# A change to a kernel

A Trainium2 kernel in Tile for eight cores. Each change is traced through the code before it is run; then its result is given, and at the end why.

## The inputs

From the reference program:

~~~python
kernel_name = 'mk_prb_d2_jaxref_r4_85ad11'
~~~

The reference program's inputs, by name, type and shape, before any split over the cores:

~~~text
L0_attn_encodings: bfloat16 [8, 1024, 256]
L0_attn_attn_W: bfloat16 [256, 768]
L0_attn_attn_b: bfloat16 [768]
L0_attn_out_W: bfloat16 [256, 256]
L0_attn_out_b: bfloat16 [256]
L0_ffn_router_w: bfloat16 [256, 8]
L0_ffn_router_b: bfloat16 [8]
L0_ffn_expert_w: bfloat16 [8, 256, 256]
L0_ffn_expert_b: bfloat16 [8, 256]
L1_attn_W1: bfloat16 [512, 256]
L1_attn_b1: bfloat16 [512]
L1_attn_W2: bfloat16 [256, 512]
L1_attn_b2: bfloat16 [256]
L1_attn_Wq: bfloat16 [256, 256]
L1_attn_Wk: bfloat16 [256, 256]
L1_attn_Wv: bfloat16 [256, 256]
L1_attn_Wo: bfloat16 [256, 256]
L1_ffn_W_exp: bfloat16 [256, 1024]
L1_ffn_b_exp: bfloat16 [1024]
L1_ffn_up_weights: bfloat16 [10, 512, 2, 2]
L1_ffn_up_bias: bfloat16 [1024]
L1_ffn_down_weights: bfloat16 [10, 512, 2, 2]
L1_ffn_W_con: bfloat16 [1024, 256]
L1_ffn_b_con: bfloat16 [256]
L1_ffn_down_bias: bfloat16 [256]
~~~

## The kernel

This version passes the check below. Parts that the changes do not touch are left out, as marked.

~~~python
import numpy as np
import concourse.bass as bass
import concourse.tile as tile
from concourse import mybir
F32 = mybir.dt.float32
F16 = mybir.dt.float16
BF16 = mybir.dt.bfloat16
I32 = mybir.dt.int32
ALU = mybir.AluOpType
ACT = mybir.ActivationFunctionType
AX = mybir.AxisListType
SHIFT = 50.0
EPS6 = 1e-6
RG = [list(range(8))]
def input_shard_spec():
    ax = ("core_a", "core_b", "hbm")
    return {
        "L0_attn_encodings": (ax, None, None),
        "L1_ffn_W_exp": (ax, None),
        "L1_ffn_W_con": (None, ax),
    }
def kernel(tc, ins, outs):
    nc = tc.nc
    V, S, G, PE, SP = nc.vector, nc.scalar, nc.gpsimd, nc.tensor, nc.sync
    out = outs[0]
    NOSYNC = mybir.DependencyInfo(mybir.DependencyClass.NoSync, mybir.DependencyReason.DATA)
    pid = SP.partition_id()
    cst = tc.alloc_tile_pool(name="cst", bufs=1)
    wk = tc.alloc_tile_pool(name="wk", bufs=2)
    ps = tc.alloc_tile_pool(name="ps", bufs=1, space=bass.MemoryType.PSUM)
    dram = tc.alloc_tile_pool(name="dram", bufs=1, space=bass.MemoryType.DRAM)
    def ctile(shape, dt, name):
        return cst.tile(shape, dt, name=name, tag=name)
    def stile(shape, dt, name, tag, bufs=1):
        return cst.tile(shape, dt, name=name, tag=tag, bufs=bufs)
    def wtile(shape, dt, tag, bufs=2):
        return wk.tile(shape, dt, name=tag, tag=tag, bufs=bufs)
    def sbank():
        return ps.tile([128, 2, 512], F32, name="S", tag="S", bufs=3)
    def obank():
        return ps.tile([128, 16, 17], F32, name="O", tag="O", bufs=1)
    def mbank(shape=(128, 512), dt=F32):
        return ps.tile(list(shape), dt, name="m", tag="m", bufs=1)
    last = {}
    def after(inst, prev):
        tc.add_manual_dep(inst.ins, prev.ins.name, NOSYNC, reason="order")
    def mm(key, o, lhsT, rhs, start, stop, **kw):
        i = PE.matmul(o, lhsT, rhs, start=start, stop=stop, skip_group_check=True, **kw)
        if key is not None:
            if key in last:
                after(i, last[key])
            last[key] = i
        return i
    def tp(key, o, in_, ident):
        i = PE.transpose(o, in_, ident)
        if key in last:
            after(i, last[key])
        last[key] = i
        return i
# ... lines 60 to 92 left out
    for nm in ("up", "down"):
        bw[nm] = ctile([128, 7, 4], BF16, "bw" + nm)
        bh[nm] = ctile([128, 3, 4, 4], BF16, "bh" + nm)
    def loads_a():
        SP.dma_start(Wr[:], ins["L0_ffn_router_w"][:, :].rearrange("(k p) n -> p k n", p=128))
        SP.dma_start(rbrow[0:1, :], ins["L0_ffn_router_b"][None, :])
        SP.dma_start(eb[0:8, :], ins["L0_ffn_expert_b"][:, :])
        SP.dma_start(eb[32:33, :], ins["L0_attn_out_b"][None, :])
        for e in range(0, 8, 2):
            SP.dma_start(eW[:, e:e + 2], ins["L0_ffn_expert_w"][e:e + 2].rearrange("e (k p) n -> p e k n", p=128))
        SP.dma_start(oW[:], ins["L0_attn_out_W"][:, :].rearrange("(k p) n -> p k n", p=128))
    def loads_b():
        SP.dma_start(W1n[:], ins["L1_attn_W1"][:, :].rearrange("(k p) n -> p k n", p=128))
        SP.dma_start(b1n[:], ins["L1_attn_b1"][:].rearrange("(b p) -> p b", p=128))
        SP.dma_start(W2n[:], ins["L1_attn_W2"][:, :].rearrange("(k p) n -> p k n", p=128))
    def load_w(nm):
        Wn[nm] = stile([128, 2, 256], BF16, nm + "n", "stg", 3)
        SP.dma_start(Wn[nm][:], ins["L1_attn_" + nm][:, :].rearrange("(k p) n -> p k n", p=128))
    def loads_c():
        SP.dma_start(crow[0:1, :], ins["L1_ffn_b_con"][None, :])
        SP.dma_start(crow[32:33, :], ins["L1_ffn_down_bias"][None, :])
        SP.dma_start(upb[:], ins["L1_ffn_up_bias"][:].rearrange("(b p) -> p b", p=128))
        SP.dma_start(bexp[:], ins["L1_ffn_b_exp"][:].rearrange("(b p) -> p b", p=128))
        SP.dma_start(Wex[:], ins["L1_ffn_W_exp"][:, :])
        SP.dma_start(Wco[:], ins["L1_ffn_W_con"][:, :].rearrange("(b p) c -> p b c", p=128))
        for nm in ("up", "down"):
            w = ins["L1_ffn_%s_weights" % nm]
            for k in range(3):
                SP.dma_start(bh[nm][:, k], w[7 + k].rearrange("(q p) u v -> p q (u v)", p=128))
            yield
            for i in range(7):
                s = 2 ** i
                src = w[i, bass.ds(pid * 64, 64)].rearrange("(a r) u v -> a r (u v)", r=s)
                for bit in range(2):
                    if s == 1:
                        SP.dma_start(bw[nm][bit::2, i, :], src[:, 0, :])
                    elif s <= 8:
                        for r in range(s):
                            SP.dma_start(bw[nm][bit * s + r::2 * s, i, :], src[:, r, :])
                    else:
                        for a in range(64 // s):
                            SP.dma_start(bw[nm][a * 2 * s + bit * s:a * 2 * s + bit * s + s, i, :], src[a])
                yield
# ... lines 136 to 156 left out
    for j in range(2):
        for k in range(2):
            (S.copy if k else V.tensor_copy)(Wqk0[:, j, k, :, 0:16], aWv[:, k, :, 16 * j:16 * j + 16])
    Wv0 = ctile([128, 2, 256], BF16, "Wv0")
    G.tensor_copy(Wv0[:].rearrange("p k (h c) -> p k h c", c=16), aWv[:, :, :, 32:48])
    brow = wtile([128, 4, 16, 32], BF16, "spo", bufs=1)
    G.memset(brow[:], 0.0)
# ... lines 164 to 167 left out
    V.tensor_copy(brow[0:1, 3, :, 0:16], b2r[:].rearrange("p (h c) -> p h c", c=16))
    vrow = ctile([128, 256], BF16, "vrow")
    G.memset(vrow[:], 0.0)
    V.tensor_copy(vrow[0:1, :].rearrange("p (h c) -> p h c", c=16), abv[:, :, 32:48])
    bcol = ctile([128, 16], F32, "bcol")
    pb = mbank([128, 16])
    for j in range(16):
        mm("bcol", pb[:, j:j + 1], brow[:].rearrange("p a h c -> p (a h c)")[:, j * 128:(j + 1) * 128], ones_b[:, 0:1], True, True)
    V.tensor_copy(bcol[:], pb[:])
    eta = ctile([128, 4], F32, "eta")
# ... lines 178 to 180 left out
    def rsqrt(o, a, n, tag, n_it=3):
        h = wtile([128, n], I32, tag + "h")
        V.tensor_scalar(h[:], a.bitcast(I32), 1, None, ALU.logical_shift_right)
        V.tensor_scalar(o.bitcast(I32), h[:], -1.0, float(magic), ALU.mult, ALU.add)
        t = wtile([128, n], F32, tag + "t")
        for _ in range(n_it):
            V.tensor_tensor(t[:], o, o, ALU.mult)
            V.scalar_tensor_tensor(t[:], t[:], -0.5, a, ALU.mult, ALU.mult)
            V.scalar_tensor_tensor(o, t[:], 1.5, o, ALU.add, ALU.mult)
    def ln_stats(src, tag):
        st = wtile([128, 4, 6], F32, tag + "st")
        mv = wtile([128, 4, 2], F32, tag + "mv")
        for t in range(4):
            V.bn_stats(st[:, t], src[:, t])
            V.bn_aggr(mv[:, t], st[:, t])
        ve = wtile([128, 4], F32, tag + "ve")
        V.tensor_scalar(ve[:], mv[:, :, 1], 1e-5, None, ALU.add)
        rs = wtile([128, 4], F32, tag + "rs")
        rsqrt(rs[:], ve[:], 4, tag + "r", 2)
        return mv, rs
    def transpose_chunk(dst, src, ident, key, dt=F16, act=False):
        p = mbank([128, 4, 2, 128], dt)
        for t in range(4):
            for k in range(2):
                tp(key, p[:, t, k], src[:, t, 128 * k:128 * k + 128], ident)
        for k in range(2):
            (S.copy if act and k else V.tensor_copy)(dst[:, k].rearrange("p (t q) -> p t q", q=128), p[:, :, k])
    class Layer:
        pass
    def attn_state(L):
        st = Layer()
        st.qT = stile([128, 4, 1024], F16, "qT%d" % L, "A%d" % (2 * L))
        st.kT = stile([128, 4, 1024], F16, "kT%d" % L, "A%d" % (2 * L + 1))
        st.V = ctile([128, 8, 16, 17], F16, "V%d" % L)
        st.L = L
        st.kb = ctile([128, 4, 4, 32 if L == 0 else 64], F16, "kb%d" % L)
        G.memset(st.V[:, :, :, 16:17], 1.0)
        return st
    def project_v(st, c, srcT, W, bias, base):
        p = sbank()
        pv = p[:].rearrange("p a (t n) -> p (a t) n", n=256)
        for t in range(4):
            for k in range(2):
                mm(("v", st.L, c, t // 2), pv[:, t], srcT[:, k, base + t * 128:base + t * 128 + 128], W[:, k], k == 0, k == 1 and bias is None)
            if bias is not None:
                mm(("v", st.L, c, t // 2), pv[:, t], ones_b[:, 0:128], bias[:], False, True)
        V.tensor_copy(st.V[:, 4 * c:4 * c + 4, :, 0:16], pv.rearrange("p t (h j) -> p t h j", j=16))
    def stand_in(st, c, quads):
        L = st.L
        nk = 32 if L == 0 else 64
        n = 16 * len(quads)
        cm = wtile([128, len(quads), 4, 4], F32, "cm%d" % L)
        for gi, g in enumerate(quads):
            if c == 0:
                V.tensor_tensor(st.kb[:, g], st.kT[:, g, 0:nk].unsqueeze(1).to_broadcast([128, 4, nk]),
                                hmask[:].unsqueeze(2).to_broadcast([128, 4, nk]), ALU.mult)
            if L == 0:
                p = mbank([128, 4, 4, nk])
                pv = p[:]
            else:
                p = sbank()
                pv = p[:].rearrange("p a (t h k) -> p (a t) h k", k=nk, h=4)
            for t in range(4):
                mm(("mx", L, c, g, t * 4 * nk // 512), pv[:, t], st.qT[:, g, c * 512 + t * 128:c * 512 + t * 128 + 128],
                   st.kb[:, g], True, True)
            cv = cm[:, gi].rearrange("p h t -> p t h")
            lo = 0
            if L == 0 and c == 0:
                mk = wtile([128, 4, nk], F32, "mk")
                V.tensor_tensor(mk[:], pv[:, 0], mneg[:, 0:nk].unsqueeze(1).to_broadcast([128, 4, nk]), ALU.add)
                V.tensor_reduce(cm[:, gi, :, 0], mk[:], AX.X, ALU.max)
                lo = 1
            V.tensor_reduce(cv[:, lo:4], pv[:, lo:4], AX.X, ALU.max)
            yield
        cn = wtile([128, n], F16, "cn%d" % L)
        V.tensor_scalar(cn[:], cm[:].rearrange("p g h t -> p (g h t)"), -1.0, -SHIFT, ALU.mult, ALU.add)
        p = mbank([128, 128], F16)
        tp(("cT", L, c, quads[0]), p[0:n, :], cn[:], id16[:])
        cT = wtile([n, 128], F16, "cT%d" % L)
        V.tensor_copy(cT[:], p[0:n, :])
        for gi, g in enumerate(quads):
            SP.dma_start(st.qT[16::32, g, c * 512:c * 512 + 512], cT[16 * gi:16 * gi + 16, :])
        yield
    class Filler:
        def __init__(self):
            self.q = []
            self.done = set()
        def add(self, name, gen):
            self.q.append((name, gen))
        def step(self):
            while self.q:
                name, gen = self.q[0]
                try:
                    next(gen)
                    return True
                except StopIteration:
                    self.done.add(name)
                    self.q.pop(0)
            return False
        def need(self, *names):
            for nm in names:
                while nm not in self.done:
                    assert self.step() or nm in self.done, nm
    fill = Filler()
    act_last = [None]
    act_fence = [None]
    def run_batches(units):
        prev = [None]
        def emit_scores(u, cfg):
            st, g, q0 = u["st"], u["g"], u["c"] * 512
            grp = []
            lastmm = None
            for pr in range(2):
                p = sbank()
                for hi in range(2):
                    r = 32 * (2 * pr + hi)
                    for (kt, qlo, col, w) in cfg:
                        lastmm = mm(("s", id(p), hi), p[:, hi, col:col + w], st.kT[r:r + 32, g, kt * 128:kt * 128 + 128],
                                    st.qT[r:r + 32, g, q0 + qlo:q0 + qlo + w], True, True)
                grp.append(p)
                keep.append(p)
            w = sum(f[3] for f in cfg)
            pts = []
            for p in grp:
                P = wtile([128, 2, 512], BF16, "P", bufs=6)
                i = S.activation(P[:, :, 0:w], p[:, :, 0:w], ACT.Exp)
                if act_fence[0] is not None:
                    after(i, act_fence[0])
                    act_fence[0] = None
                act_last[0] = i
                for (kt, qlo, col, ww) in cfg:
                    if st.L == 0 and kt * 128 >= q0:
                        G.affine_select(P[:, :, col:col + 128], P[:, :, col:col + 128], pattern=[[0, 2], [1, 128]],
                                        compare_op=ALU.is_ge, fill=0.0, base=0, channel_multiplier=-1)
                pts.append(P)
            return pts, lastmm
        def emit_av(u, cfg, first, lst, pts, smm):
            st, g = u["st"], u["g"]
            if first:
                u["O"] = obank()
                i = mm(("o", id(u)), u["O"][:].rearrange("p a b -> p (a b)"), zero_b[:, 0:128], zero_b[:, 0:272], True, False)
                if smm is not None:
                    after(i, smm)
            O = u["O"]
            for pr in range(2):
                for hi in range(2):
                    h = 4 * g + 2 * pr + hi
                    for (kt, qlo, col, w) in cfg:
                        for t in range(qlo // 128, 4):
                            o = col + (t * 128 - qlo)
                            i = mm(("o", id(u)), O[:, t * 4 + 2 * pr + hi, :], pts[pr][:, hi, o:o + 128], st.V[:, kt, h, :], False, False)
                            if smm is not None:
                                after(i, smm)
                                smm = None
            if lst:
                u["fin"](O)
        acc = 0.0
        for u in units:
            if u.get("start"):
                u["start"]()
            fill.need(*u.get("needs", ()))
            n = len(u["cfgs"])
            for bi, cfg in enumerate(u["cfgs"]):
                pts, lm = emit_scores(u, cfg)
                if prev[0] is not None:
                    emit_av(*prev[0], lm)
                prev[0] = (u, cfg, bi == 0, bi == n - 1, pts)
                acc += u.get("rate", 0)
                while acc >= 1:
                    acc -= 1
                    fill.step()
        emit_av(*prev[0], None)
    keep = []
    zero_b = ctile([128, 272], BF16, "zero_b")
    G.memset(zero_b[:], 0.0)
    def normalise(O, a, g):
        r = wtile([128, 16], F32, "rec")
        V.reciprocal(r[:], O[:, :, 16])
        V.tensor_tensor(a[:, :, 64 * g:64 * g + 64].rearrange("p t (h j) -> p t h j", j=16),
                        O[:, :, 0:16].rearrange("p (t h) j -> p t h j", h=4),
                        r[:].rearrange("p (t h) -> p t h", h=4).unsqueeze(3).to_broadcast([128, 4, 4, 16]), ALU.mult)
    def kfull(c, kts):
        return [[(kt, 0, 0, 512)] for kt in kts]
    def kdiag(c):
        b = 4 * c
        return [[(b, 0, 0, 512)], [(b + 1, 128, 0, 384), (b + 3, 384, 384, 128)], [(b + 2, 256, 0, 256)]]
    st0 = attn_state(0)
    xn0T = ctile([128, 2, 1024], F16, "xn0T")
    lnst = {}
    def ln0(c):
        sl = slice(4 * c, 4 * c + 4)
        mv, rs = ln_stats(x[:, sl], "l0_%d" % c)
        lnst[c] = (mv, rs)
        xn = wtile([128, 4, 256], F16, "xn")
        for t in range(4):
            V.tensor_scalar(xn[:, t], x[:, 4 * c + t], mv[:, t, 0:1], rs[:, t:t + 1], ALU.subtract, ALU.mult)
        transpose_chunk(xn0T[:, :, c * 512:c * 512 + 512], xn, id16[:], ("t0", c), act=(c == 0))
        yield
    def kq0(c, g):
        p = sbank()
        for j, qk in enumerate((1, 0)):
            for k in range(2):
                mm(("qk0", c, qk, g), p[:, j], Wqk0[:, qk, k, 4 * g:4 * g + 4].rearrange("p h c -> p (h c)"),
                   xn0T[:, k, c * 512:c * 512 + 512], k == 0, k == 1)
        S.activation(st0.kT[:, g, c * 512:c * 512 + 512], p[:, 0], ACT.Identity, bias=bcol[:, 4 + g:5 + g])
        V.tensor_scalar(st0.qT[:, g, c * 512:c * 512 + 512], p[:, 1], bcol[:, g:g + 1], 0.25, ALU.add, ALU.mult)
        yield
    def v0(c):
        project_v(st0, c, xn0T, Wv0, vrow, c * 512)
        yield
    a0 = [stile([128, 4, 256], F16, "a0_%d" % c, "at", 3) for c in range(2)]
    xres = [ctile([128, 4, 256], F32, "xres%d" % c) for c in range(2)]
    x1 = xres
    gdram = dram.tile([8, 1024], F16, name="gdram")
    ghT = ctile([128, 1024], F16, "ghT")
    G.memset(ghT[:], 0.0)
    G.memset(ghT[32:33, :], 1.0)
    pr8 = ctile([128, 8], F32, "pr8")
    G.iota(pr8[:], pattern=[[-1, 8]], base=8, channel_multiplier=0, allow_small_or_imprecise_dtypes=True)
    cs = ctile([128, 2, 8], F32, "cs")
    def moe(c):
        xT = wtile([128, 2, 512], BF16, "xT", bufs=1)
        transpose_chunk(xT[:], x[:, 4 * c:4 * c + 4], idb[:], ("tx", c), BF16)
        yield
        mv, rs = lnst[c]
        lg = wtile([128, 4, 8], F32, "lg")
        if c == 0:
            pcs = mbank([128, 2, 8])
            for k in range(2):
                mm("cs", pcs[:, 0], ones_b[:, 0:128], Wr[:, k], k == 0, k == 1)
            mm("cs", pcs[:, 1], ones_b[:, 0:128], rbrow[:], True, True)
            V.tensor_copy(cs[:], pcs[:])
        pl = mbank([128, 4, 8])
# ... lines 414 to 416 left out
        B = lambda ap: ap.unsqueeze(2).to_broadcast([128, 4, 8])
        W8 = lambda ap: ap.unsqueeze(1).to_broadcast([128, 4, 8])
        mc = wtile([128, 4, 8], F32, "mc")
        V.tensor_tensor(mc[:], B(mv[:, :, 0]), W8(cs[:, 0]), ALU.mult)
        V.tensor_tensor(lg[:], pl[:], mc[:], ALU.subtract)
        V.tensor_tensor(lg[:], lg[:], B(rs[:]), ALU.mult)
        V.tensor_tensor(lg[:], lg[:], W8(cs[:, 1]), ALU.add)
        mx = wtile([128, 4], F32, "mx")
        V.tensor_reduce(mx[:], lg[:], AX.X, ALU.max)
        eq = wtile([128, 4, 8], F32, "eq")
        V.tensor_tensor(eq[:], lg[:], B(mx[:]), ALU.is_equal)
        V.tensor_tensor(eq[:], eq[:], W8(pr8[:]), ALU.mult)
        m2 = wtile([128, 4], F32, "m2")
        V.tensor_reduce(m2[:], eq[:], AX.X, ALU.max)
        V.tensor_tensor(eq[:], eq[:], B(m2[:]), ALU.is_equal)
        V.tensor_tensor(lg[:], lg[:], B(mx[:]), ALU.subtract)
        ex = wtile([128, 4, 8], F32, "ex")
        S.activation(ex[:], lg[:], ACT.Exp)
        sm = wtile([128, 4], F32, "sm")
        V.tensor_reduce(sm[:], ex[:], AX.X, ALU.add)
        V.reciprocal(sm[:], sm[:])
        gh = wtile([128, 4, 32], F16, "gh")
        V.memset(gh[:], 0.0)
        V.tensor_tensor(gh[:, :, 0:8], eq[:], B(sm[:]), ALU.mult)
        yield
        pt = mbank([128, 128], F16)
        tp(("gT", c), pt[:], gh[:].rearrange("p t e -> p (t e)"), id16[:])
        gT = wtile([128, 128], F16, "gT")
        V.tensor_copy(gT[:], pt[:])
        for t in range(4):
            SP.dma_start(gdram[:, c * 512 + t * 128:c * 512 + t * 128 + 128], gT[32 * t:32 * t + 8, :])
        SP.dma_start(ghT[0:8, c * 512:c * 512 + 512], gdram[:, c * 512:c * 512 + 512])
        gb = stile([128, 8, 512], F16, "gb", "big", 2)
        SP.dma_start(gb[:], gdram[:, c * 512:c * 512 + 512].partition_broadcast(128))
        yield
        for tp_ in range(2):
            pv = mbank([128, 2, 256])
            q0 = c * 512 + tp_ * 256
            for t in range(2):
                mm(("moe", c, tp_), pv[:, t], ghT[:, q0 + t * 128:q0 + t * 128 + 128], eb[:], t == 0, False)
            for e in range(8):
                m = wtile([128, 2, 256], F16, "xm", bufs=4)
                V.tensor_tensor(m[:], xn0T[:, :, q0:q0 + 256], gb[:, e, tp_ * 256:tp_ * 256 + 256].unsqueeze(1).to_broadcast([128, 2, 256]), ALU.mult)
                for t in range(2):
                    for k in range(2):
                        mm(("moe", c, tp_), pv[:, t], m[:, k, t * 128:t * 128 + 128], eW[:, e, k], False, e == 7 and k == 1)
            V.tensor_tensor(xres[c][:, 2 * tp_:2 * tp_ + 2], pv[:], x[:, 4 * c + 2 * tp_:4 * c + 2 * tp_ + 2], ALU.add)
            yield
    W1T = ctile([128, 2, 4, 128], BF16, "W1T")
    b1c = ctile([128, 4], F32, "b1c")
    W2p = ctile([128, 4, 16, 32], BF16, "W2p")
    WT = {"Wq": ctile([128, 2, 16, 32], BF16, "Wqp"), "Wk": ctile([128, 2, 16, 32], BF16, "Wkp"),
          "Wv": ctile([128, 2, 256], BF16, "WvT"), "Wo": ctile([128, 2, 256], BF16, "WoT")}
    def prep1():
        G.memset(W2p[:], 0.0)
        G.memset(WT["Wq"][:], 0.0)
        G.memset(WT["Wk"][:], 0.0)
        V.tensor_tensor(b1c[:], b1n[:], W1n[:, :, 0], ALU.subtract)
        p = mbank([128, 2, 4, 128], BF16)
        for k in range(2):
            for o in range(4):
                tp("w1", p[:, k, o], W1n[:, o, 128 * k:128 * k + 128], idb[:])
        V.tensor_copy(W1T[:], p[:])
        yield
        p = mbank([128, 4, 2, 128], BF16)
        for k in range(4):
            for o in range(2):
                tp("w2", p[:, k, o], W2n[:, o, 128 * k:128 * k + 128], idb[:])
        V.tensor_copy(W2p[:, :, :, 0:16], p[:].rearrange("p k o (h j) -> p k (o h) j", j=16))
        yield
        for nm in ("Wk", "Wv", "Wq", "Wo"):
            load_w(nm)
        for nm in ("Wk", "Wv", "Wq", "Wo"):
            p = mbank([128, 2, 2, 128], BF16)
            for k in range(2):
                for o in range(2):
                    tp(("w", nm), p[:, k, o], Wn[nm][:, o, 128 * k:128 * k + 128], idb[:])
            if nm in ("Wq", "Wk"):
                V.tensor_copy(WT[nm][:, :, :, 0:16], p[:].rearrange("p k o (h j) -> p k (o h) j", j=16))
            else:
                V.tensor_copy(WT[nm][:].rearrange("p k (o n) -> p k o n", o=2), p[:])
            yield
# ... lines 499 to 504 left out
    def ffn_low():
        pi = ctile([128, 7], I32, "pi")
        G.iota(pi[:], pattern=[[0, 7]], base=0, channel_multiplier=1)
        bitm = ctile([128, 7], F32, "bitm")
        bi = ctile([128, 7], I32, "bi")
        for i in range(7):
            V.tensor_scalar(bi[:, i:i + 1], pi[:, i:i + 1], i, 1, ALU.logical_shift_right, ALU.bitwise_and)
        V.tensor_copy(bitm[:], bi[:])
        for u, nm in enumerate(("up", "down")):
            w = bw[nm]
            wd = ctile([128, 7], F32, "wd" + nm)
            wo = ctile([128, 7], F32, "wo" + nm)
            tmp = ctile([128, 7], F32, "wt" + nm)
            V.tensor_tensor(tmp[:], w[:, :, 3], w[:, :, 0], ALU.subtract)
            V.tensor_tensor(tmp[:], tmp[:], bitm[:], ALU.mult)
            V.tensor_tensor(wd[:], tmp[:], w[:, :, 0], ALU.add)
            a, b = (1, 2) if nm == "up" else (2, 1)
            V.tensor_tensor(tmp[:], w[:, :, b], w[:, :, a], ALU.subtract)
            V.tensor_tensor(tmp[:], tmp[:], bitm[:], ALU.mult)
            V.tensor_tensor(wo[:], tmp[:], w[:, :, a], ALU.add)
            cur = idf
            order = range(6, -1, -1) if nm == "up" else range(7)
            for i in order:
                s = 2 ** i
                M = wtile([128, 128], F32, "M")
                V.tensor_scalar(M[:], idf[:], wd[:, i:i + 1], None, ALU.mult)
                Mv = M[:].rearrange("p (a t r) -> p a t r", t=2, r=s)
                Iv = idf[:].rearrange("p (a t r) -> p a t r", t=2, r=s)
                for bit in range(2):
                    V.scalar_tensor_tensor(Mv[:, :, bit], Iv[:, :, 1 - bit], wo[:, i:i + 1], Mv[:, :, bit], ALU.mult, ALU.add)
                p = mbank([128, 128])
                PE.matmul(p[:], M[:], cur[:], start=True, stop=True)
                if i == (0 if nm == "up" else 6):
                    V.tensor_copy(Lmine[:, u], p[:])
                else:
                    nx = wtile([128, 128], F32, "Lc")
                    V.tensor_copy(nx[:], p[:])
                    cur = nx
                yield
        with tc.collective(replica_groups=RG, shared_outs=[Lall[:]], sems=1) as cc:
            (recv,) = cc.sems
            inc = cc.remote_dma_broadcast_einops(Lall[:].rearrange("p r u n -> p r (u n)"), Lmine[:].rearrange("p u n -> p (u n)"),
                                                 remote_sem=recv, repeat="R p f -> S p R f")
            cc.wait_inc(recv, inc, acquire=[Lall[:]])
        yield
    def hi_stage(src, dst, tmp, w, k, n, tr):
        s = 2 ** k
        v = lambda t: t.rearrange("p (a u r) c -> p a u r c", u=2, r=s)
        sv, dv = v(src), v(dst)
        nb = 4 // s
        for o in range(2):
            wa = w[:, k, :, (o if tr else 2 * o)]
            wb = w[:, k, :, (2 + o if tr else 2 * o + 1)]
            wa = wa.rearrange("p (a r) -> p a r", r=s).unsqueeze(3).to_broadcast([128, nb, s, n])
            wb = wb.rearrange("p (a r) -> p a r", r=s).unsqueeze(3).to_broadcast([128, nb, s, n])
            tv = tmp.rearrange("p (a r) c -> p a r c", r=s)
            G.tensor_tensor(dv[:, :, o], sv[:, :, 0], wa, ALU.mult)
            G.tensor_tensor(tv, sv[:, :, 1], wb, ALU.mult)
            G.tensor_tensor(dv[:, :, o], dv[:, :, o], tv, ALU.add)
    def ffn_high():
        N = 33
        src = ctile([128, 8, 36], BF16, "upsrc")
        p = mbank([128, 8, 32], BF16)
        for b in range(8):
            tp("wex", p[:, b], Wex[:, 128 * b:128 * b + 128], idb[0:32, 0:32])
        V.tensor_copy(src[:, :, 0:32], p[:])
        V.tensor_copy(src[:, :, 32:33], bexp[:].unsqueeze(2))
        yield
        p = mbank([128, 8, N])
        for b in range(8):
            mm("A", p[:, b], Lall[:, b, 0], src[:, b, 0:N], True, True)
        y = [ctile([128, 8, N], F32, "hy%d" % i) for i in range(2)]
        tmp = ctile([128, 4, N], F32, "htmp")
        V.tensor_copy(y[0][:], p[:])
        yield
        hi_stage(y[0][:], y[1][:], tmp[:], bh["up"], 0, N, False)
        hi_stage(y[1][:], y[0][:], tmp[:], bh["up"], 1, N, False)
        hi_stage(y[0][:], y[1][:], tmp[:], bh["up"], 2, N, False)
        V.tensor_copy(Fmine[:, 0], y[1][:, :, 0:32])
        V.tensor_tensor(hb[:], y[1][:, :, 32], upb[:], ALU.add)
        z = [ctile([128, 8, 32], F32, "hz%d" % i) for i in range(2)]
        V.tensor_copy(z[0][:], Wco[:])
        hi_stage(z[0][:], z[1][:], tmp[:, :, 0:32], bh["down"], 2, 32, True)
        hi_stage(z[1][:], z[0][:], tmp[:, :, 0:32], bh["down"], 1, 32, True)
        zb = ctile([128, 8, 32], BF16, "hzb")
        hi_stage(z[0][:], z[1][:], tmp[:, :, 0:32], bh["down"], 0, 32, True)
        V.tensor_copy(zb[:], z[1][:])
        p = mbank([128, 8, 32])
        for b in range(8):
            mm("D", p[:, b], Lall[:, b, 1], zb[:, b], True, True)
        V.tensor_copy(Fmine[:, 1], p[:])
        yield
        with tc.collective(replica_groups=RG, shared_outs=[Fall[:]], sems=1) as cc:
            (recv,) = cc.sems
            inc = cc.remote_dma_broadcast_einops(Fall[:].rearrange("p r u b n -> p r (u b n)"), Fmine[:].rearrange("p u b n -> p (u b n)"),
                                                 remote_sem=recv, repeat="R p f -> S p R f")
            cc.wait_inc(recv, inc, acquire=[Fall[:]])
        yield
        for b0 in range(0, 8, 4):
            p = mbank([128, 2, 4, 128], BF16)
            for k in range(2):
                for b in range(4):
                    w = wtile([128, 128], BF16, "fw", bufs=4)
                    G.tensor_copy(w[:].rearrange("p (r n) -> p r n", n=32), Fall[:, 4 * k:4 * k + 4, 0, b0 + b])
                    tp(("fup", b0), p[:, k, b], w[:], idb[:])
            V.tensor_copy(Wup[:, :, b0:b0 + 4], p[:])
            yield
    st1 = attn_state(1)
    xn1T = ctile([128, 2, 1024], F16, "xn1T")
    def post0(c):
        aT = wtile([128, 2, 512], F16, "aT", bufs=1)
        transpose_chunk(aT, a0[c], id16[:], ("at0", c))
        yield
        p = sbank()
        pv = p[:].rearrange("p a (t n) -> p (a t) n", n=256)
        for t in range(4):
            for k in range(2):
                mm(("op0", c, t // 2), pv[:, t], aT[:, k, t * 128:t * 128 + 128], oW[:, k], k == 0, k == 1)
        V.tensor_tensor(x1[c][:], pv, xres[c][:], ALU.add)
        yield
    def pre1a(c):
        tag = "l1"
        cs_ = slice(c * 512, c * 512 + 512)
        mv, rs = ln_stats(x1[c][:], tag)
        xn = wtile([128, 4, 256], F16, "xn")
        for t in range(4):
            V.tensor_scalar(xn[:, t], x1[c][:, t], mv[:, t, 0:1], rs[:, t:t + 1], ALU.subtract, ALU.mult)
        sp = wtile([128, 4, 256], F16, "sp", bufs=1)
        V.tensor_scalar(sp[:], xn[:], 8.0, -8.0, ALU.min, ALU.max)
        sq = wtile([128, 256], F16, "sq")
        tm = lambda n, nm: wtile([128, n], F32, "lm" + nm)
        ss = tm(4, "ss")
        for t in range(4):
# ... lines 638 to 643 left out
        z = tm(4, "z")
        V.tensor_scalar(z[:], y0[:], 1.0 + EPS6, None, ALU.max)
        d0 = tm(4, "d0")
        V.tensor_tensor(d0[:], y0[:], z[:], ALU.subtract)
        rm = tm(8, "rm")
        V.tensor_tensor(rm[:, 0:4], z[:], z[:], ALU.mult)
        V.tensor_scalar(rm[:, 0:4], rm[:, 0:4], -1.0, 1e-12, ALU.add, ALU.max)
        V.tensor_tensor(rm[:, 4:8], d0[:], d0[:], ALU.mult)
        V.tensor_tensor(rm[:, 4:8], ss[:], rm[:, 4:8], ALU.subtract)
        V.tensor_scalar(rm[:, 4:8], rm[:, 4:8], EPS6, None, ALU.max)
        sr = tm(8, "sr")
        rsqrt(sr[:], rm[:], 8, "rq2")
# ... lines 656 to 662 left out
        for _ in range(2):
            e = tm(4, "e")
            S.activation(e[:], l[:], ACT.Exp)
            n_ = tm(4, "n")
            V.tensor_tensor(n_[:], w[:], e[:], ALU.subtract)
            V.tensor_tensor(e[:], w[:], e[:], ALU.add)
            V.reciprocal(e[:], e[:])
            V.scalar_tensor_tensor(n_[:], n_[:], 2.0, e[:], ALU.mult, ALU.mult)
            V.tensor_tensor(l[:], l[:], n_[:], ALU.add)
        V.tensor_scalar(l[:], l[:], 1e-3, None, ALU.max)
        f = tm(4, "f")
        V.tensor_scalar(f[:], sr[:, 4:8], EPS6, None, ALU.add)
        V.reciprocal(f[:], f[:])
        V.tensor_tensor(f[:], f[:], l[:], ALU.mult)
        V.tensor_copy(sp[:, :, 0:1], d0[:].unsqueeze(2))
        vv = wtile([128, 4, 256], F16, "vv", bufs=1)
        for t in range(4):
            V.tensor_scalar(vv[:, t], sp[:, t], f[:, t:t + 1], None, ALU.mult)
        yield
        vT = wtile([128, 2, 512], F16, "vT", bufs=1)
        vTs[c] = vT
        transpose_chunk(vT[:], vv, id16[:], ("tv", c))
        yield
        transpose_chunk(xn1T[:, :, cs_], xn, id16[:], ("tn", c))
        yield
    def pre1b(c):
        cs_ = slice(c * 512, c * 512 + 512)
        vT = vTs[c]
        for gp in range(2):
            p = sbank()
            for gi in range(2):
                g = 2 * gp + gi
                for k in range(2):
                    mm(("k1", c, g), p[:, gi], WT["Wk"][:, k, 4 * g:4 * g + 4].rearrange("p h c -> p (h c)"), vT[:, k], k == 0, k == 1)
            V.tensor_scalar(st1.kT[:, 2 * gp:2 * gp + 2, cs_], p[:], bcol[:, 8:9], None, ALU.add)
            yield
        project_v(st1, c, vT, WT["Wv"], None, 0)
        yield
    def pre1c(c):
        cs_ = slice(c * 512, c * 512 + 512)
        vT = vTs[c]
        h1T = wtile([128, 4, 512], F16, "h1T", bufs=1)
        for ob in range(0, 4, 2):
            p = sbank()
            for i in range(2):
                for k in range(2):
                    mm(("h1", c, ob, i), p[:, i], W1T[:, k, ob + i], xn1T[:, k, cs_], k == 0, k == 1)
                S.activation(h1T[:, ob + i], p[:, i], ACT.Tanh, bias=b1c[:, ob + i:ob + i + 1])
            yield
        for g in range(4):
            p = sbank()
            for k in range(4):
                mm(("h2", c, g), p[:, 0], W2p[:, k, 4 * g:4 * g + 4].rearrange("p h c -> p (h c)"), h1T[:, k], k == 0, k == 3)
            for k in range(2):
                mm(("q1", c, g), p[:, 1], WT["Wq"][:, k, 4 * g:4 * g + 4].rearrange("p h c -> p (h c)"), vT[:, k], k == 0, k == 1)
            u = wtile([128, 512], F32, "u", bufs=2)
            S.activation(u[:], p[:, 0], ACT.Tanh, bias=bcol[:, 12 + g:13 + g])
            V.tensor_scalar(u[:], u[:], 0.025, eta[:, g:g + 1], ALU.mult, ALU.add)
            V.tensor_tensor(st1.qT[:, g, cs_], p[:, 1], u[:], ALU.mult)
            yield
        yield from stand_in(st1, c, range(4))
# ... lines 724 to 726 left out
    def save(O, g):
        V.tensor_copy(Oh[g][:], O[:])
    def addnorm(O, g):
        V.tensor_tensor(Oh[g][:], Oh[g][:], O[:], ALU.add)
        normalise(Oh[g], a1[0], g)
    hT = [stile([128, 8, 512], BF16, "hT%d" % c, "A%d" % c) for c in range(2)]
    xr2 = x1
    def ffn_up():
        if True:
            for b0 in range(0, 8):
                p = sbank()
                for c in range(2):
                    for k in range(2):
                        mm(("up", c, b0), p[:, c], Wup[:, k, b0], xn1T[:, k, c * 512:c * 512 + 512], k == 0, k == 1)
                for c in range(2):
                    i = S.activation(hT[c][:, b0, :], p[:, c], ACT.Gelu, bias=hb[:, b0:b0 + 1])
                    after(i, act_last[0])
                    act_last[0] = i
                    act_fence[0] = i
    def ffn_down(c):
        for tp_ in range(2):
            pv = mbank([128, 2, 256])
            for t in range(2):
                key = ("dn", c, tp_)
                q0 = tp_ * 256 + t * 128
                mm(key, pv[:, t], ones_b[:, 0:128], crow[:], t == 0, False)
                for b in range(8):
                    mm(key, pv[:, t], hT[c][:, b, q0:q0 + 128], Fall[:, :, 1, b], False, b == 7)
            V.tensor_tensor(xr2[c][:, 2 * tp_:2 * tp_ + 2], pv[:], x1[c][:, 2 * tp_:2 * tp_ + 2], ALU.add)
            yield
    def post1(c):
        aT = wtile([128, 2, 512], F16, "aT", bufs=1)
        transpose_chunk(aT, a1[c], id16[:], ("at1", c))
        p = sbank()
        pv = p[:].rearrange("p a (t n) -> p (a t) n", n=256)
        for t in range(4):
            for k in range(2):
                mm(("op1", c, t // 2), pv[:, t], aT[:, k, t * 128:t * 128 + 128], WT["Wo"][:, k], k == 0, k == 1)
        sp = wtile([128, 4, 256], F32, "spo", bufs=1)
        V.tensor_scalar(sp[:], pv, 80.0, -80.0, ALU.min, ALU.max)
        ss = wtile([128, 4], F32, "sso")
        sq = wtile([128, 256], F32, "sqo", bufs=1)
        for t in range(4):
            V.scalar_tensor_tensor(sq[:, 1:256], sp[:, t, 1:256], 1.0, sp[:, t, 1:256], ALU.mult, ALU.mult, accum_out=ss[:, t:t + 1])
        a = wtile([128, 4], F32, "ao")
        V.tensor_scalar(a[:], ss[:], 0.01, 1.0 + EPS6, ALU.mult, ALU.add)
        y = wtile([128, 4], F32, "yo")
        rsqrt(y[:], a[:], 4, "rqo")
        V.scalar_tensor_tensor(sp[:, :, 0:1], y[:].unsqueeze(2), 10.0, a[:].unsqueeze(2), ALU.mult, ALU.mult)
        fo = wtile([128, 4, 256], BF16, "fo")
        V.scalar_tensor_tensor(fo[:].rearrange("p t n -> p (t n)"), sp[:].rearrange("p t n -> p (t n)"), 0.1,
                               xr2[c][:].rearrange("p t n -> p (t n)"), ALU.mult, ALU.add)
        for hf in range(2):
            every = stile([128, 8, 512], BF16, "every", "big", 2)
            with tc.collective(replica_groups=RG, shared_outs=[every[:]], sems=1) as cc:
                (recv,) = cc.sems
                inc = cc.remote_dma_broadcast_einops(every[:], fo[:, 2 * hf:2 * hf + 2].rearrange("p t n -> p (t n)"), remote_sem=recv, repeat="R p f -> S p R f")
                cc.wait_inc(recv, inc, acquire=[every[:]])
            for r in range(8):
                eng = SP if r % 2 == 0 else S
                r0 = c * 512 + hf * 256
                eng.dma_start(out[r, r0:r0 + 256, :].rearrange("(t p) d -> p t d", p=128),
                              every[:, r].rearrange("p (t d) -> p t d", d=256))
    fill.add("ln00", ln0(0))
    for g in range(4):
        fill.add("kq00%d" % g, kq0(0, g))
        if g == 1:
            fill.add("v00", v0(0))
        fill.add("mx00%d" % g, stand_in(st0, 0, [g]))
    fill.add("ln01", ln0(1))
    for g in range(4):
        fill.add("kq01%d" % g, kq0(1, g))
        if g == 1:
            fill.add("v01", v0(1))
        fill.add("mx01%d" % g, stand_in(st0, 1, [g]))
    def late():
        fill.add("lc", loads_c())
        fill.add("moe0", moe(0))
        fill.add("post00", post0(0))
        fill.add("pre1a0", pre1a(0))
        fill.add("prep1", prep1())
        fill.add("pre1b0", pre1b(0))
        fill.add("pre1c0", pre1c(0))
        fill.add("moe1", moe(1))
        fill.add("low", ffn_low())
    def late2():
        fill.add("post01", post0(1))
        fill.add("pre1a1", pre1a(1))
        fill.add("pre1b1", pre1b(1))
        fill.add("pre1c1", pre1c(1))
        fill.add("high", ffn_high())
    def late3():
        fill.need("high")
        ffn_up()
        fill.add("dn0", ffn_down(0))
        fill.add("dn1", ffn_down(1))
    units = []
    fill.need("mx000")
    loads_a()
    loads_b()
    for g in range(4):
        units.append(dict(st=st0, g=g, c=0, cfgs=kdiag(0), fin=(lambda O, g=g: normalise(O, a0[0], g)), needs=["mx00%d" % g, "v00"], rate=2))
    for g in range(4):
        units.append(dict(st=st0, g=g, c=1, cfgs=kfull(1, range(4)) + kdiag(1), fin=(lambda O, g=g: normalise(O, a0[1], g)),
                          needs=["mx01%d" % g, "v01"], start=(late if g == 0 else None), rate=1.9))
    for g in range(4):
        units.append(dict(st=st1, g=g, c=0, cfgs=kfull(0, range(4)), fin=(lambda O, g=g: save(O, g)),
                          needs=["pre1c0"], start=(late2 if g == 0 else None), rate=1.5))
    for g in range(4):
        units.append(dict(st=st1, g=g, c=0, cfgs=kfull(0, range(4, 8)), fin=(lambda O, g=g: addnorm(O, g)),
                          needs=["pre1b1"], rate=1.5))
    for g in range(4):
        units.append(dict(st=st1, g=g, c=1, cfgs=kfull(1, range(8)), fin=(lambda O, g=g: normalise(O, a1[1], g)),
                          needs=["pre1c1"], start=(late3 if g == 0 else None), rate=0.5))
        if g == 2:
            units[-1]["start"] = lambda: post1(0)
    run_batches(units)
    fill.need("dn0", "dn1")
    post1(1)
    for p in (dram, ps, wk, cst):
        p.release()
~~~

## The check

Each version is built for the chip and then run in the instruction-level simulator with its race detector on. The run must end, and the outputs must be finite and agree with the reference within bounds. A version can fail by a data race, a semaphore race, a deadlock, NaN or inf, wrong values, a read of memory that it has not written, or a refusal by the build. The simulator fills memory that was never written with NaN and refuses most reads of bytes that still belong to an earlier tile. Tile gives a tile its slot at its first write; tiles of one tag take their slots in the order in which the code first writes them, while other ready work may be reordered; a deadlock over slots is found when the kernel is built. The race detector takes semaphore waits and drains, with what follows from them, as order. Queue order serves between TensorE's matmuls and transposes, except in the row-tile case below; on another engine it does not order a compute instruction's write after an earlier compute instruction's read, whatever the distance. It also counts as data races, when nothing orders them, two engines on one PSUM bank and 32-partition quadrant, reads included; two matmuls from different row tiles of one tiling mode into one bank and quadrant; and two Pool instructions in which different Q7 cores both read or both write the same 16 partitions, the cores being counted from each operand's start partition. A wait on an engine's compute instruction covers its earlier compute instructions. Most reads of SBUF or PSUM bytes last written under another tensor's name are refused, padding included.

## Change 1, to the kernel above

~~~diff
--- before.py
+++ after.py
@@ -187,11 +187,13 @@
             V.tensor_tensor(t[:], o, o, ALU.mult)
             V.scalar_tensor_tensor(t[:], t[:], -0.5, a, ALU.mult, ALU.mult)
             V.scalar_tensor_tensor(o, t[:], 1.5, o, ALU.add, ALU.mult)
-    def ln_stats(src, tag):
+    def ln_stats(src, tag, prev=None):
         st = wtile([128, 4, 6], F32, tag + "st")
         mv = wtile([128, 4, 2], F32, tag + "mv")
         for t in range(4):
-            V.bn_stats(st[:, t], src[:, t])
+            i = V.bn_stats(st[:, t], src[:, t])
+            if prev is not None:
+                after(i, prev)
             V.bn_aggr(mv[:, t], st[:, t])
         ve = wtile([128, 4], F32, tag + "ve")
         V.tensor_scalar(ve[:], mv[:, :, 1], 1e-5, None, ALU.add)
@@ -216,7 +218,7 @@
         st.kb = ctile([128, 4, 4, 32 if L == 0 else 64], F16, "kb%d" % L)
         G.memset(st.V[:, :, :, 16:17], 1.0)
         return st
-    def project_v(st, c, srcT, W, bias, base):
+    def project_v(st, c, srcT, W, bias, base, act=False):
         p = sbank()
         pv = p[:].rearrange("p a (t n) -> p (a t) n", n=256)
         for t in range(4):
@@ -224,7 +226,7 @@
                 mm(("v", st.L, c, t // 2), pv[:, t], srcT[:, k, base + t * 128:base + t * 128 + 128], W[:, k], k == 0, k == 1 and bias is None)
             if bias is not None:
                 mm(("v", st.L, c, t // 2), pv[:, t], ones_b[:, 0:128], bias[:], False, True)
-        V.tensor_copy(st.V[:, 4 * c:4 * c + 4, :, 0:16], pv.rearrange("p t (h j) -> p t h j", j=16))
+        (S.copy if act else V.tensor_copy)(st.V[:, 4 * c:4 * c + 4, :, 0:16], pv.rearrange("p t (h j) -> p t h j", j=16))
     def stand_in(st, c, quads):
         L = st.L
         nk = 32 if L == 0 else 64
@@ -260,28 +262,41 @@
         V.tensor_copy(cT[:], p[0:n, :])
         for gi, g in enumerate(quads):
             SP.dma_start(st.qT[16::32, g, c * 512:c * 512 + 512], cT[16 * gi:16 * gi + 16, :])
-        yield
-    class Filler:
+        yield 0.5
+    class Lane:
         def __init__(self):
             self.q = []
-            self.done = set()
+            self.t = 0.0
         def add(self, name, gen):
             self.q.append((name, gen))
         def step(self):
             while self.q:
                 name, gen = self.q[0]
                 try:
-                    next(gen)
+                    d = next(gen)
+                    self.t = max(self.t, clock[0]) + (2.0 if d is None else d)
                     return True
                 except StopIteration:
-                    self.done.add(name)
+                    done.add(name)
                     self.q.pop(0)
             return False
-        def need(self, *names):
-            for nm in names:
-                while nm not in self.done:
-                    assert self.step() or nm in self.done, nm
-    fill = Filler()
+    clock = [0.0]
+    done = set()
+    lanes = [Lane(), Lane()]
+    A, B = lanes
+    def tick(dt):
+        clock[0] += dt
+        for ln in lanes:
+            while ln.q and ln.t <= clock[0]:
+                t0 = ln.t
+                if not ln.step():
+                    break
+                ln.t = min(ln.t, t0 + (ln.t - max(t0, clock[0]))) if t0 > clock[0] - dt else ln.t
+    def need(*names):
+        for nm in names:
+            while nm not in done:
+                if not any([ln.step() for ln in lanes if nm in [q[0] for q in ln.q]]):
+                    assert nm in done, nm
     act_last = [None]
     act_fence = [None]
     def run_batches(units):
@@ -334,21 +349,17 @@
                                 smm = None
             if lst:
                 u["fin"](O)
-        acc = 0.0
         for u in units:
             if u.get("start"):
                 u["start"]()
-            fill.need(*u.get("needs", ()))
+            need(*u.get("needs", ()))
             n = len(u["cfgs"])
             for bi, cfg in enumerate(u["cfgs"]):
                 pts, lm = emit_scores(u, cfg)
                 if prev[0] is not None:
                     emit_av(*prev[0], lm)
                 prev[0] = (u, cfg, bi == 0, bi == n - 1, pts)
-                acc += u.get("rate", 0)
-                while acc >= 1:
-                    acc -= 1
-                    fill.step()
+                tick(2 * (sum(f[3] for f in cfg) * 2 * 0.833e-3 + 0.06))
         emit_av(*prev[0], None)
     keep = []
     zero_b = ctile([128, 272], BF16, "zero_b")
@@ -367,15 +378,16 @@
     st0 = attn_state(0)
     xn0T = ctile([128, 2, 1024], F16, "xn0T")
     lnst = {}
+    lnlast = [None]
     def ln0(c):
         sl = slice(4 * c, 4 * c + 4)
-        mv, rs = ln_stats(x[:, sl], "l0_%d" % c)
+        mv, rs = ln_stats(x[:, sl], "l0_%d" % c, lnlast[0])
         lnst[c] = (mv, rs)
         xn = wtile([128, 4, 256], F16, "xn")
         for t in range(4):
-            V.tensor_scalar(xn[:, t], x[:, 4 * c + t], mv[:, t, 0:1], rs[:, t:t + 1], ALU.subtract, ALU.mult)
+            lnlast[0] = V.tensor_scalar(xn[:, t], x[:, 4 * c + t], mv[:, t, 0:1], rs[:, t:t + 1], ALU.subtract, ALU.mult)
         transpose_chunk(xn0T[:, :, c * 512:c * 512 + 512], xn, id16[:], ("t0", c), act=(c == 0))
-        yield
+        yield 4.5
     def kq0(c, g):
         p = sbank()
         for j, qk in enumerate((1, 0)):
@@ -386,7 +398,7 @@
         V.tensor_scalar(st0.qT[:, g, c * 512:c * 512 + 512], p[:, 1], bcol[:, g:g + 1], 0.25, ALU.add, ALU.mult)
         yield
     def v0(c):
-        project_v(st0, c, xn0T, Wv0, vrow, c * 512)
+        project_v(st0, c, xn0T, Wv0, vrow, c * 512, act=(c == 0))
         yield
     a0 = [stile([128, 4, 256], F16, "a0_%d" % c, "at", 3) for c in range(2)]
     xres = [ctile([128, 4, 256], F32, "xres%d" % c) for c in range(2)]
@@ -438,7 +450,7 @@
         gh = wtile([128, 4, 32], F16, "gh")
         V.memset(gh[:], 0.0)
         V.tensor_tensor(gh[:, :, 0:8], eq[:], B(sm[:]), ALU.mult)
-        yield
+        yield 4.0
         pt = mbank([128, 128], F16)
         tp(("gT", c), pt[:], gh[:].rearrange("p t e -> p (t e)"), id16[:])
         gT = wtile([128, 128], F16, "gT")
@@ -448,7 +460,7 @@
         SP.dma_start(ghT[0:8, c * 512:c * 512 + 512], gdram[:, c * 512:c * 512 + 512])
         gb = stile([128, 8, 512], F16, "gb", "big", 2)
         SP.dma_start(gb[:], gdram[:, c * 512:c * 512 + 512].partition_broadcast(128))
-        yield
+        yield 8.0
         for tp_ in range(2):
             pv = mbank([128, 2, 256])
             q0 = c * 512 + tp_ * 256
@@ -461,7 +473,7 @@
                     for k in range(2):
                         mm(("moe", c, tp_), pv[:, t], m[:, k, t * 128:t * 128 + 128], eW[:, e, k], False, e == 7 and k == 1)
             V.tensor_tensor(xres[c][:, 2 * tp_:2 * tp_ + 2], pv[:], x[:, 4 * c + 2 * tp_:4 * c + 2 * tp_ + 2], ALU.add)
-            yield
+            yield 5.0
     W1T = ctile([128, 2, 4, 128], BF16, "W1T")
     b1c = ctile([128, 4], F32, "b1c")
     W2p = ctile([128, 4, 16, 32], BF16, "W2p")
@@ -546,7 +558,7 @@
             inc = cc.remote_dma_broadcast_einops(Lall[:].rearrange("p r u n -> p r (u n)"), Lmine[:].rearrange("p u n -> p (u n)"),
                                                  remote_sem=recv, repeat="R p f -> S p R f")
             cc.wait_inc(recv, inc, acquire=[Lall[:]])
-        yield
+        yield 9.0
     def hi_stage(src, dst, tmp, w, k, n, tr):
         s = 2 ** k
         v = lambda t: t.rearrange("p (a u r) c -> p a u r c", u=2, r=s)
@@ -576,7 +588,7 @@
         y = [ctile([128, 8, N], F32, "hy%d" % i) for i in range(2)]
         tmp = ctile([128, 4, N], F32, "htmp")
         V.tensor_copy(y[0][:], p[:])
-        yield
+        yield 15.0
         hi_stage(y[0][:], y[1][:], tmp[:], bh["up"], 0, N, False)
         hi_stage(y[1][:], y[0][:], tmp[:], bh["up"], 1, N, False)
         hi_stage(y[0][:], y[1][:], tmp[:], bh["up"], 2, N, False)
@@ -599,7 +611,7 @@
             inc = cc.remote_dma_broadcast_einops(Fall[:].rearrange("p r u b n -> p r (u b n)"), Fmine[:].rearrange("p u b n -> p (u b n)"),
                                                  remote_sem=recv, repeat="R p f -> S p R f")
             cc.wait_inc(recv, inc, acquire=[Fall[:]])
-        yield
+        yield 9.0
         for b0 in range(0, 8, 4):
             p = mbank([128, 2, 4, 128], BF16)
             for k in range(2):
@@ -678,7 +690,7 @@
         vv = wtile([128, 4, 256], F16, "vv", bufs=1)
         for t in range(4):
             V.tensor_scalar(vv[:, t], sp[:, t], f[:, t:t + 1], None, ALU.mult)
-        yield
+        yield 15.0
         vT = wtile([128, 2, 512], F16, "vT", bufs=1)
         vTs[c] = vT
         transpose_chunk(vT[:], vv, id16[:], ("tv", c))
@@ -787,61 +799,63 @@
                 r0 = c * 512 + hf * 256
                 eng.dma_start(out[r, r0:r0 + 256, :].rearrange("(t p) d -> p t d", p=128),
                               every[:, r].rearrange("p (t d) -> p t d", d=256))
-    fill.add("ln00", ln0(0))
+    A.add("ln00", ln0(0))
     for g in range(4):
-        fill.add("kq00%d" % g, kq0(0, g))
+        A.add("kq00%d" % g, kq0(0, g))
         if g == 1:
-            fill.add("v00", v0(0))
-        fill.add("mx00%d" % g, stand_in(st0, 0, [g]))
-    fill.add("ln01", ln0(1))
+            A.add("v00", v0(0))
+        A.add("mx00%d" % g, stand_in(st0, 0, [g]))
+    A.add("ln01", ln0(1))
     for g in range(4):
-        fill.add("kq01%d" % g, kq0(1, g))
+        A.add("kq01%d" % g, kq0(1, g))
         if g == 1:
-            fill.add("v01", v0(1))
-        fill.add("mx01%d" % g, stand_in(st0, 1, [g]))
+            A.add("v01", v0(1))
+        A.add("mx01%d" % g, stand_in(st0, 1, [g]))
+    A.add("moe0", moe(0))
     def late():
-        fill.add("lc", loads_c())
-        fill.add("moe0", moe(0))
-        fill.add("post00", post0(0))
-        fill.add("pre1a0", pre1a(0))
-        fill.add("prep1", prep1())
-        fill.add("pre1b0", pre1b(0))
-        fill.add("pre1c0", pre1c(0))
-        fill.add("moe1", moe(1))
-        fill.add("low", ffn_low())
+        B.add("lc", loads_c())
+        B.add("prep1", prep1())
+        B.add("moe1", moe(1))
+        B.add("low", ffn_low())
+        need("moe0")
+        A.add("post00", post0(0))
+        A.add("pre1a0", pre1a(0))
+        A.add("pre1b0", pre1b(0))
+        A.add("pre1c0", pre1c(0))
     def late2():
-        fill.add("post01", post0(1))
-        fill.add("pre1a1", pre1a(1))
-        fill.add("pre1b1", pre1b(1))
-        fill.add("pre1c1", pre1c(1))
-        fill.add("high", ffn_high())
+        A.add("post01", post0(1))
+        A.add("pre1a1", pre1a(1))
+        A.add("pre1b1", pre1b(1))
+        A.add("pre1c1", pre1c(1))
+        B.add("high", ffn_high())
     def late3():
-        fill.need("high")
+        need("high")
         ffn_up()
-        fill.add("dn0", ffn_down(0))
-        fill.add("dn1", ffn_down(1))
+        B.add("dn0", ffn_down(0))
+        B.add("dn1", ffn_down(1))
+    def late4():
+        need("dn0")
+        post1(0)
     units = []
-    fill.need("mx000")
+    need("mx000")
     loads_a()
     loads_b()
     for g in range(4):
-        units.append(dict(st=st0, g=g, c=0, cfgs=kdiag(0), fin=(lambda O, g=g: normalise(O, a0[0], g)), needs=["mx00%d" % g, "v00"], rate=2))
+        units.append(dict(st=st0, g=g, c=0, cfgs=kdiag(0), fin=(lambda O, g=g: normalise(O, a0[0], g)), needs=["mx00%d" % g, "v00"]))
     for g in range(4):
         units.append(dict(st=st0, g=g, c=1, cfgs=kfull(1, range(4)) + kdiag(1), fin=(lambda O, g=g: normalise(O, a0[1], g)),
-                          needs=["mx01%d" % g, "v01"], start=(late if g == 0 else None), rate=1.9))
+                          needs=["mx01%d" % g, "v01"], start=(late if g == 1 else None)))
     for g in range(4):
         units.append(dict(st=st1, g=g, c=0, cfgs=kfull(0, range(4)), fin=(lambda O, g=g: save(O, g)),
-                          needs=["pre1c0"], start=(late2 if g == 0 else None), rate=1.5))
+                          needs=["pre1c0"], start=(late2 if g == 0 else None)))
     for g in range(4):
         units.append(dict(st=st1, g=g, c=0, cfgs=kfull(0, range(4, 8)), fin=(lambda O, g=g: addnorm(O, g)),
-                          needs=["pre1b1"], rate=1.5))
+                          needs=["pre1b1"]))
     for g in range(4):
         units.append(dict(st=st1, g=g, c=1, cfgs=kfull(1, range(8)), fin=(lambda O, g=g: normalise(O, a1[1], g)),
-                          needs=["pre1c1"], start=(late3 if g == 0 else None), rate=0.5))
-        if g == 2:
-            units[-1]["start"] = lambda: post1(0)
+                          needs=["pre1c1"], start={1: late3, 3: late4}.get(g)))
     run_batches(units)
-    fill.need("dn0", "dn1")
+    need("dn0", "dn1")
     post1(1)
     for p in (dram, ps, wk, cst):
         p.release()
~~~

### Trace

**Step 1. The diff, hunk by hunk.**
- `ln_stats`: optional NoSync edge on each `bn_stats`. No buffer changes.
- `project_v`: `S.copy` may evacuate the S-tag PSUM tile (two banks) into `st.V`.
- `stand_in`: the last yield returns 0.5.
- `Filler` becomes two `Lane` objects `A`, `B` with `clock`, `done`, `tick`, `need`. This sets the emission order of all side work.
- `run_batches`: `rate` is replaced by `tick`.
- `ln0`: the edge through `lnlast`, yield 4.5. `v0`: ScalarE copy for c=0.
- Yield weights change in `moe`, `ffn_low`, `ffn_high`, `pre1a`.
- Queues: `moe0` joins A early. `late` starts at unit g==1 of c=1. `loads_c`, `prep1`, `moe1`, `low`, `high`, `dn0`, `dn1` go to B; `post0*`, `pre1*` go to A. `late3` moves to g==1, and `late4` at g==3 needs `dn0`.

**Step 2. The edge in `ln_stats`.** Could it close a cycle? `ln0(0)` passes None. `ln0(1)` passes the last `tensor_scalar` of c=0, which does not depend on the statistics of c=1. Both are VectorE instructions and the edge points backwards in the code, so there is no cycle.

**Step 3. ScalarE copy in `project_v`.** PSUM fp32 is read and fp16 is written to SBUF. The Trainium skill's PSUM page lets ScalarE read PSUM, and the write-width rule concerns PSUM outputs only. The tile `p` is read by this one copy after its matmuls, which Tile makes it wait for. The operand is legal. `st.V` columns 0:16 keep a single writer per chunk.

**Step 4. Name capture.** Does `B = lambda ap: ...` in `moe` destroy the lane `B`? The assignment is local to `moe`, and `late` reads the enclosing `B`, so the names stay apart.

**Step 5. Cost of one tick.** A batch of width 512 advances the clock by 2*(512*2*0.000833+0.06) = 1.825984; width 256 gives 0.972992. `kdiag` has widths 512, 384+128 and 256, so 4.62496 per unit. Four c=0 units bring the clock to 18.49984. A c=1 layer-0 unit costs 4*1.825984+4.62496 = 11.928896.

**Step 6. Lane A until `late`.** `need("mx000")` runs ln00 (4.5), kq000 (2), mx000 (2, 0.5). `done` is set only when the generator is exhausted, so the same step also runs kq001 (2): t = 11. Unit 0 needs v00: v00 (2), then mx001 (2): 15. Unit 1: 0.5 and kq002: 17.5. Unit 2: 2, 0.5, 2: 22. Unit 3: 2, 0.5 and ln01 4.5: 29. The first c=1 unit adds kq010 2, mx010 2.5, kq011 2, v01 2, mx011 2: 39.5. The clock always lies below t, so ticks never step A.

At g==1 the clock is 30.428736 and `late` calls `need("moe0")`. It adds 0.5, then 2+2.5+2+2.5 for the remaining kq/mx, then 2+4+8+5+5 for the printed yields of `moe`: t = 73. The middle of `moe` is partly left out; that affects this sum. Extra yields there would only raise t.

**Step 7. Does `need("moe0")` end cleanly?** On the last call `moe0` raises StopIteration, `done.add` runs, the queue is empty and `step` returns False. `assert nm in done` holds. Then post00, pre1a0, pre1b0, pre1c0 are added.

**Step 8. Lane B from `late`.** The queue is lc, prep1, moe1, low, with t = 0. The first tick is at 32.25472: t0 = 0 is not above `clock - dt`, so t = 34.25472. From then on the `min` keeps t0 + 2, so step k (k ≥ 2) becomes due at 34.25472 + 2(k-2).

`loads_c` yields once after the `k` loop and once for each of seven `i`, for two names: 16 steps. Every one costs the default 2.0 although it holds only DMA issues. So `prep1`'s first part is step 17, due at 64.25472; its second is step 18, due at 66.25472; its sixth printed yield is step 22, due at 74.25472.

Layer 0 ends at 18.49984 + 4*11.928896 = 66.215424. Step 17 has run and step 18 has not.

**Step 9. What is forced at layer 1?** The first layer-1 unit runs `late2`, then `need("pre1c0")`. The comprehension steps only lanes `if nm in [q[0] for q in ln.q]`. `pre1c0` is in A, so A runs post00, pre1a0, pre1b0, pre1c0 in one go while B stands still. Could ticks have run part of it? A's t is 73 against 66.2, so none ran, and no tick occurs inside `need`.

**Step 10. Who wrote the weights that `pre1b0` and `pre1c0` read?** `prep1`'s first part holds the `G.memset` of `W2p`, `WT["Wq"]`, `WT["Wk"]`, then `b1c` and `W1T`. The second part copies into `W2p`. The later parts load and transpose Wk, Wv, Wq, Wo.

At this moment `WT["Wk"]` holds zeros, and `WT["Wv"]` has had no memset and no copy. `pre1b(0)` executes `project_v(st1, c, vT, WT["Wv"], None, 0)`, whose matmuls take `W[:, k]` from a tile whose first write comes later in the code. Could dependency tracking delay the read? A later write is recorded as a write after this read, so it cannot supply it. Nothing in `need` ties `pre1b0` to `prep1`; the old single queue put `prep1` ahead.

The unprinted lines of `pre1a` are untouched by the diff, and `need` is a new name, so nothing printed restores the order.

**Step 11. Consequences beyond that read.** `WT["Wk"]`, `WT["Wq"]` and `W2p` would be used as zeros, making K and Q wrong even if the first fault were tolerated. The same `WT["Wv"]` read would otherwise send NaN into `st1.V`.

**Step 12. Remaining places.** `late3` needs `high`, which drains B in order through low; `Wup` and `hb` are written before `ffn_up`. `late4` needs `dn0` before `post1(0)`, and the tail needs both before `post1(1)`. These orders hold.

**Step 13. Weighing.** The emission order is fixed in Python, so the fault of step 10 is certain on every schedule. The value faults of step 11 come behind it. The forecast is a read of `WT["Wv"]` before anything has written it, met when the layer-1 V projection is emitted or run; NaN is the nearest alternative label.

Verdict before the run: it reads memory that it has not written, or goes out of bounds (chance of passing: 3 in 100).

### Result

The version read memory that it had not written, or went out of bounds.

~~~text
concourse.bass_interp.WorkerFailure: Worker process crashed during simulation: 1 (exit code 1), 2 (exit code 1), 3 (exit code 1), 4 (exit code 1), 5 (exit code 1), 6 (exit code 1), 7 (exit code 1), 8 (exit code 1)
Worker 1 raised RuntimeError: Attempt to read data for sbuf tensor WvT_223 (id: 58) accessed memory that's uninitialized
(The other workers' errors are in this exception's `raised`, and on stderr.)
~~~

## Trying a fix

Step 10: `WvT_223` is the tile named "WvT", `WT["Wv"]`, read in `pre1b(0)` before `prep1`. The repair must tie lane A to lane B's writers. The same slip: `post0(1)` lacks `moe1`, and forcing `pre1c0` starts `post01` before the last `normalise` into `a0[1]`.

~~~diff
--- before.py
+++ after.py
@@ -625,4 +625,5 @@
     xn1T = ctile([128, 2, 1024], F16, "xn1T")
     def post0(c):
+        need("moe%d" % c)
         aT = wtile([128, 2, 512], F16, "aT", bufs=1)
         transpose_chunk(aT, a0[c], id16[:], ("at0", c))
@@ -699,4 +700,5 @@
         yield
     def pre1b(c):
+        need("prep1")
         cs_ = slice(c * 512, c * 512 + 512)
         vT = vTs[c]
@@ -824,4 +826,5 @@
         A.add("pre1c0", pre1c(0))
     def late2():
+        need("pre1c0")
         A.add("post01", post0(1))
         A.add("pre1a1", pre1a(1))
~~~

`pre1b` now drains lane B through `prep1`, and `post0(1)` through `moe1`; neither call steps lane A, so no running generator is re-entered. `late2` finishes `pre1c0` before `post01` is queued, so `post01` starts on a tick, after the pending `normalise`. No tile is added. The remaining risk is a slot or ordering fault from the two-lane order, perhaps in left-out lines; the printed shared tags keep a workable order. Chance of passing: 80 in 100.

The patched version passed the check.

The run confirms that the three `need` calls pass together; none was tested alone, nor was the version run on a chip. They cure the missing order and keep both lanes. Given up is a little interleaving: `prep1` is drained at `pre1b(0)`, with `moe1`'s first part. The forecast's "`post01` starts on a tick" is false: lane A's t reaches at least 122.5, so `need("pre1b1")` at 95.431168 starts it, still after the `normalise`.

## Why change 1 failed

The rule, from the message and the code: a tile's writer has to be emitted before its reader, since a later write cannot supply an earlier read. The old single queue gave this by placing `prep1` ahead of `pre1b0`. A chip would be harmed too: the matmul would take leftover SBUF bytes, and `WT["Wk"]`, `WT["Wq"]` and `W2p` would be read as zeros (not run).

The trace in hindsight. The forecast was right; steps 8 to 10 decided it, and their clock sums hold. Step 9 is incomplete. The `step` that exhausts `pre1c0` goes on, as step 6 notes for `mx000`, to `post01`, already added by `late2`. Its first part transposes `a0[1]`, while the last batch of layer 0, whose `normalise` writes columns 192:256 of that tile, is still held in `prev`. That is a second read emitted before its write (not run alone). In the patched version `late2` calls `need("pre1c0")` before it adds `post01`, so that `step` finds the lane empty.

Step 12 left out the second part of `post01` against `moe1`, which writes `xres[1]`. By the printed yields `moe1`'s fifth part is due at 95.25472 and `need("pre1b1")` starts at 95.431168, so in the failing version that order held only by 0.18 of clock and depends on left-out lines of `moe`. The patched version states it in `post0`. The message does not show the effect of step 11's zero weights.

To carry over. When one ordered work queue is split into several, list for each moved generator the tiles that it reads and confirm that an explicit wait or the order within one queue, not an estimated clock, has their writer emitted first.
